# A change to a kernel

A Trainium2 kernel in raw Bass. Each change is traced through the code before it is run; then its result is given, and at the end why.

## The reference

~~~python
import numpy as np
import jax
import jax.numpy as jnp
def _softmax(x, axis=-1):
    return jax.nn.softmax(x, axis=axis)
def _gelu(x):
    return jax.nn.gelu(x, approximate=True)
def _silu(x):
    return jax.nn.silu(x)
def _sigmoid(x):
    return jax.nn.sigmoid(x)
def _layernorm(x, axis=-1, eps=1e-05):
    m = jnp.mean(x, axis=axis, keepdims=True)
    v = jnp.var(x, axis=axis, keepdims=True)
    return (x - m) / jnp.sqrt(v + eps)
def _scatter_add(tgt, idx, src, axis=0):
    return tgt.at[idx].add(src)
def _segment_sum(src, seg, n):
    return jax.ops.segment_sum(src, seg, n)
kernel_name = 'mk_xattn_ffn_d1_seqx_r2_876ec2'
def setup_inputs(seed: int=0):
    np.random.seed(seed)
    _w = jnp.asarray
    def _rec_inputs():
        import jax
        import jax.numpy as jnp
        _rk = jax.random.key(seed)
        x = -0.0002928 + 1 * jax.random.normal(jax.random.fold_in(_rk, 1), (4, 1024, 512), jnp.float32)
        _lenS = 1024 - jax.random.randint(jax.random.fold_in(_rk, 7), (4,), 0, max(1, 1024 // 4) + 1, jnp.int32)
        _lenS2 = 2048 - jax.random.randint(jax.random.fold_in(_rk, 8), (4,), 0, max(1, 2048 // 4) + 1, jnp.int32)
        _ctx_1024P = jax.random.normal(jax.random.fold_in(_rk, 11), (4, 16, 512), jnp.float32)
        _ctx_1024c = jax.random.dirichlet(jax.random.fold_in(_rk, 511), 0.3 * jnp.ones((16,), jnp.float32), (4, 2048))
        _ctx_1024t = jnp.einsum('bsk,bkd->bsd', _ctx_1024c, _ctx_1024P)
        _ctx_1024t = _ctx_1024t * jax.lax.rsqrt(jnp.mean(jnp.square(_ctx_1024t)) + 1e-12) * 0.953939
        ctx_1024 = -1.39393e-06 + 0.999914 * (_ctx_1024t + 0.3 * jax.random.normal(jax.random.fold_in(_rk, 611), (4, 2048, 512), jnp.float32))
        _validS = jnp.arange(1024)[None, :] < _lenS[:, None]
        _validS2 = jnp.arange(2048)[None, :] < _lenS2[:, None]
        _causal = jnp.tril(jnp.ones((1024, 1024), dtype=bool))
        mask_BxS_bf1 = jnp.ones((4, 1024), dtype=bool)
        return (x, ctx_1024, mask_BxS_bf1)
    x, ctx_1024, mask_BxS_bf1 = _rec_inputs()
    def _L0_xattn_setup():
        import jax, jax.numpy as jnp
        import numpy as np
        NUM_HEADS = 16
        TOKEN_DIM = 512
        D_HEAD = TOKEN_DIM // NUM_HEADS
        def masked_softmax(scores, mask):
            scores = jnp.clip(scores, -50.0, 50.0)
            exp_scores = jnp.exp(scores)
            if mask is not None:
                exp_scores = jnp.where(mask, exp_scores, 0.0)
            denom = jnp.sum(exp_scores, axis=-1, keepdims=True)
            denom = jnp.where(denom <= 0.0, 1.0, denom)
            return exp_scores / denom
        key = jax.random.key(seed)
        ks = jax.random.split(key, 8)
        B, Sq, Sk = (2, 1024, 1024)
        scale = 1.0 / np.sqrt(TOKEN_DIM)
        return {'Q': jax.random.normal(ks[0], (B, Sq, TOKEN_DIM), dtype=jnp.float32), 'K': jax.random.normal(ks[1], (B, Sk, TOKEN_DIM), dtype=jnp.float32), 'V': jax.random.normal(ks[2], (B, Sk, TOKEN_DIM), dtype=jnp.float32), 'mask': jnp.ones((B, Sq), dtype=bool), 'W_q': jax.random.normal(ks[3], (TOKEN_DIM, TOKEN_DIM), dtype=jnp.float32) * scale, 'W_k': jax.random.normal(ks[4], (TOKEN_DIM, TOKEN_DIM), dtype=jnp.float32) * scale, 'W_v': jax.random.normal(ks[5], (TOKEN_DIM, TOKEN_DIM), dtype=jnp.float32) * scale, 'W_o': jax.random.normal(ks[6], (TOKEN_DIM, TOKEN_DIM), dtype=jnp.float32) * scale}
    _L0_xattn_all = _L0_xattn_setup()
    _L0_xattn_in = {k: v for k, v in _L0_xattn_all.items() if k in ('W_q', 'W_k', 'W_v', 'W_o')}
    del _L0_xattn_all
    def _L0_ffn_setup():
        import jax, jax.numpy as jnp
        import numpy as np
        INT8_MAX = 127.0
        def _absmax_scale(x, axes):
            amax = jnp.max(jnp.abs(x), axis=axes, keepdims=True)
            return jnp.maximum(amax, 1e-12) / INT8_MAX
        key = jax.random.key(seed)
        k1, k2 = jax.random.split(key)
        lhs = jax.random.normal(k1, (4, 4096, 512), dtype=jnp.float32)
        rhs = jax.random.normal(k2, (512, 512), dtype=jnp.float32)
        return {'lhs': lhs, 'rhs': rhs}
    _L0_ffn_all = _L0_ffn_setup()
    _L0_ffn_in = {k: v for k, v in _L0_ffn_all.items() if k in ('rhs',)}
    del _L0_ffn_all
    return {'x': x, 'ctx_1024': ctx_1024, 'mask_BxS_bf1': mask_BxS_bf1, 'L0_xattn_W_q': _L0_xattn_in['W_q'], 'L0_xattn_W_k': _L0_xattn_in['W_k'], 'L0_xattn_W_v': _L0_xattn_in['W_v'], 'L0_xattn_W_o': _L0_xattn_in['W_o'], 'L0_ffn_rhs': _L0_ffn_in['rhs']}
def reference(x, ctx_1024, mask_BxS_bf1, L0_xattn_W_q, L0_xattn_W_k, L0_xattn_W_v, L0_xattn_W_o, L0_ffn_rhs):
    import jax
    import jax.numpy as jnp
    def _L0_xattn_ref(Q, K, V, mask, W_q, W_k, W_v, W_o):
        import jax, jax.numpy as jnp
        import numpy as np
        NUM_HEADS = 16
        TOKEN_DIM = 512
        D_HEAD = TOKEN_DIM // NUM_HEADS
        def masked_softmax(scores, mask):
            scores = jnp.clip(scores, -50.0, 50.0)
            exp_scores = jnp.exp(scores)
            if mask is not None:
                exp_scores = jnp.where(mask, exp_scores, 0.0)
            denom = jnp.sum(exp_scores, axis=-1, keepdims=True)
            denom = jnp.where(denom <= 0.0, 1.0, denom)
            return exp_scores / denom
        B = Q.shape[0]
        q = (Q @ W_q.T).reshape(B, -1, NUM_HEADS, D_HEAD).transpose(0, 2, 1, 3)
        k = (K @ W_k.T).reshape(B, -1, NUM_HEADS, D_HEAD).transpose(0, 2, 1, 3)
        v = (V @ W_v.T).reshape(B, -1, NUM_HEADS, D_HEAD).transpose(0, 2, 1, 3)
        scores = jnp.einsum('bhqd,bhkd->bhqk', q, k) / np.sqrt(D_HEAD)
        m = mask[:, None, :, None] if mask is not None else None
        attn = masked_softmax(scores, m)
        out = jnp.einsum('bhqk,bhkd->bhqd', attn, v)
        out = out.transpose(0, 2, 1, 3).reshape(B, -1, NUM_HEADS * D_HEAD)
        return out @ W_o.T
    def _L0_ffn_ref(lhs, rhs):
        import jax, jax.numpy as jnp
        import numpy as np
        INT8_MAX = 127.0
        def _absmax_scale(x, axes):
            amax = jnp.max(jnp.abs(x), axis=axes, keepdims=True)
            return jnp.maximum(amax, 1e-12) / INT8_MAX
        lhs_scale = _absmax_scale(lhs, (2,))
        rhs_scale = _absmax_scale(rhs, (0,))
        q_lhs = jnp.clip(jnp.round(lhs / lhs_scale), -INT8_MAX, INT8_MAX).astype(jnp.int8)
        q_rhs = jnp.clip(jnp.round(rhs / rhs_scale), -INT8_MAX, INT8_MAX).astype(jnp.int8)
        acc = jax.lax.dot_general(q_lhs, q_rhs, (((2,), (0,)), ((), ())), preferred_element_type=jnp.int32)
        return acc.astype(jnp.float32) * lhs_scale * rhs_scale
    x = x + _L0_xattn_ref(_layernorm(x, axis=-1), ctx_1024, ctx_1024, mask_BxS_bf1, L0_xattn_W_q, L0_xattn_W_k, L0_xattn_W_v, L0_xattn_W_o)
    x = x + _L0_ffn_ref(_layernorm(x, axis=-1), L0_ffn_rhs)
    return x
_drawn_inputs = setup_inputs
def setup_inputs(seed=0):
    import zlib
    import numpy as np
    out = dict(_drawn_inputs(seed))
    spreads = {}
    factors = {}
    for name, (base, spread) in spreads.items():
        noise = np.random.default_rng([zlib.crc32(name.encode()), seed]).standard_normal(out[name].shape)
        drawn = base * np.exp(spread * noise) if base else spread * noise
        out[name] = jnp.asarray(drawn.astype(out[name].dtype))
    for name, factor in factors.items():
        out[name] = (out[name] * factor).astype(out[name].dtype)
    return out
~~~

## The kernel

This version passes the check below. Parts that the changes do not touch are left out, as marked.

~~~python
import math
from contextlib import ExitStack
import concourse.bass as bass
from concourse import mybir
F32, F32R, BF16, U8, I32 = mybir.dt.float32, mybir.dt.float32r, mybir.dt.bfloat16, mybir.dt.uint8, mybir.dt.int32
ALU, ACT, AX = mybir.AluOpType, mybir.ActivationFunctionType, mybir.AxisListType
B, SQ, SK, D, H = 4, 1024, 2048, 512, 16
DH = D // H
G = 4
P = 128
KC = D // P
QB = 512
KT = SK // P
STEPS = 2 * KT
LAG = 2
RING = 4
CTX_HALF = 256
ROWS = 256
EPS = 1e-5
ROUND = 1.5 * 2 ** 23
CLIP = 50.0
# ... lines 22 to 38 stand in the diff
    2: [("load_raw", 1), ("load_x", 1), ("K", 0, 0), ("stats", 1)], 3: [("apply", 1), ("K", 0, 1)],
    4: [("K", 0, 2)], 5: [("K", 0, 3)], 6: [("N", 0, "k"), ("V", 0, 0, 0)], 7: [("V", 0, 0, 1)], 8: [("X", 1), ("V", 0, 1, 0)], 9: [("V", 0, 1, 1)],
    10: [("split", 1), ("Q", 0)], 11: [("Q", 1)], 12: [("Q", 2)], 13: [("Q", 3)],
    14: [("N", 2, "q"), ("K", 1, 0)], 15: [("K", 1, 1)], 16: [("K", 1, 2)], 17: [("K", 1, 3)],
# ... lines 43 to 49 stand in the diff
        self.prev = prev
        self.more = more
# ... lines 52 to 57 stand in the diff
    def at(self, slot):
        return [p for p in self.plan.get(slot, []) if (self.c if p[0] in STAGE_C else self.a)]
    def pieces(self, slot):
        return [p for p in self.at(slot) if p[0] in PIECES]
    def tiles(self):
        out = []
        for slot in range(STEPS):
            for p in self.pieces(slot):
                if p[0] not in "VO" or p[-1] == 0:
                    out.append(p[:-1] if p[0] in "VO" else p)
        return out
    def nth(self, *tile):
# ... lines 70 to 85 stand in the diff
    "v_loaded0": (0, 16, 0), "v_loaded1": (0, 16, 0), "v_loaded2": (0, 16, 0), "v_loaded3": (0, 16, 0),
    "q_loaded0": (0, 64, 0), "q_loaded1": (0, 64, 0),
    "hi_stored0": (96, 0, 0), "hi_stored1": (96, 0, 0), "lo_stored0": (96, 0, 0), "lo_stored1": (96, 0, 0),
    "v_stored": (64, 0, 0), "o_stored": (0, 64, 0), "y_stored": (0, 0, 32),
    "bound_gathered": (16, 0, 0),
    "denoms_spread": (0, 32, 0), "recips_stored": (0, 32, 0), "recips_loaded": (0, 32, 0),
# ... lines 92 to 104 stand in the diff
    def __init__(self, sems, s, it):
        self.sems, self.it, self.s = sems, it, s
# ... lines 107 to 112 stand in the diff
        eng.sem_inc(self.sems["waits_alone"], 1)
    def wait(self, eng, name, k):
        base = CREDIT + sum(self.per(name, g) * g.n for g in SEGMENTS[:self.s]) + k
        if self.seg is None or self.seg.n == 1:
            if base >= 1:
                eng.wait_ge(self.sems[name], base)
            return
        per = self.per(name, self.seg)
        assert base >= 1, (name, k, self.s)
        eng.wait_ge(self.sems[name], self.it * per + base if per else base)
def program(nc, x, ctxT, mask, wqT, wkT, wvT, woT, rhsT, out):
    es = ExitStack()
    with es:
        def sb(name, shape, dt=F32):
            return es.enter_context(nc.sbuf_tensor(name, shape, dt))
# ... lines 128 to 131 left out
        k_parts = nc.dram_tensor("k_parts", (B * G, 2, P, SK), F32).ap()
        q_parts = nc.dram_tensor("q_parts", (B * G, 2, P, SQ), F32).ap()
        v_parts = nc.dram_tensor("v_parts", (B * G, P, KT, P), F32).ap()
        o_parts = nc.dram_tensor("o_parts", (B * G, 2, P, SQ), F32).ap()
# ... lines 136 to 142 left out
        ones = sb("ones", [P, DH])
# ... lines 144 to 146 left out
        minus_half = sb("minus_half", [P, 1])
# ... lines 148 to 151 left out
        acc = sb("acc", [P, G, QB])
        raw = sb("raw", [P, KC, CTX_HALF])
        ctx_hi = sb("ctx_hi", [P, KC, CTX_HALF], F32R)
        ctx_lo = sb("ctx_lo", [P, KC, CTX_HALF], F32R)
        stage_hi = sb("stage_hi", [P, 2, ROWS], F32R)
        stage_lo = sb("stage_lo", [P, 2, ROWS], F32R)
        v_stage = sb("v_stage", [P, D])
        row_hi = sb("row_hi", [P, KC, ROWS], F32R)
        row_lo = sb("row_lo", [P, KC, ROWS], F32R)
        x_in = sb("x_in", [P, D])
        xr = sb("xr", [P, D])
        normed = sb("normed", [P, D])
# ... lines 164 to 172 stand in the diff
        denoms = sb("denoms", [P, QB])
        sums = sb("sums", [P, QB])
        o_hi = sb("o_hi", [P, QB], F32R)
        den_c = sb("den_c", [P, G * QB // P])
        recip_c = sb("recip_c", [P, G * QB // P])
# ... lines 178 to 193 left out
        dsum = pb("dsum", [P, QB])
        tile = pb("tile", [P, 2, QB])
        names = list(COUNTS)
        sems = {n: sem(n) for n in names}
# ... lines 198 to 232 left out
            t_start.wait_alone(sp, "tile_full", 0)
# ... lines 234 to 310 left out
                nc.vector.tensor_scalar(t_var[:, t:t + 1], t_mean_var[:, t, 1:2], EPS, None, ALU.add).then_inc(ts["var_ready"], 1)
# ... lines 312 to 333 left out
        def last_rows_gpsimd(pool):
            def power(t):
                pool.wait_ge(ts["var_ready"], t + 1)
                nc.gpsimd.tensor_tensor(t_rstd[:, t:t + 1], t_var[:, t:t + 1], minus_half[:, :], ALU.pow).then_inc(ts["rstd_ready"], 1)
            def add(t):
                pool.wait_ge(ts["y_scaled"], t + 1)
                nc.gpsimd.tensor_tensor(t_n[:, t, :], t_n[:, t, :], t_x[:, t, :], ALU.add).then_inc(ts["y_added"], 1)
# ... lines 341 to 346 left out
        def _(sp):
# ... lines 348 to 354 left out
            def load_k(c, j, quarter):
                src = k_parts[bass.ds(j, 1), :, :, quarter * 4 * P:(quarter + 1) * 4 * P]
                for part in range(2):
                    for twice in range(2):
                        at = 64 * twice + 32 * part
                        sp.dma_start(k_stack[at:at + DH, quarter, :, :].bitcast(F32),
                                     src[:, part].rearrange("o (h d) t -> d (o h) t", d=DH)).then_inc(sems[f"k_loaded{quarter}"], 16)
            def load_v(j, quarter):
                sp.dma_start(v_sb[:, 4 * quarter:4 * quarter + 4, :],
                             v_parts[bass.ds(j, 1), :, 4 * quarter:4 * quarter + 4, :].rearrange("o p t n -> p (o t) n")) \
                    .then_inc(sems[f"v_loaded{quarter}"], 16)
            def load_q(j, qb):
                src = q_parts[bass.ds(j, 1), :, :, qb * QB:(qb + 1) * QB]
# ... lines 368 to 373 stand in the diff
                n_tile = {"V": 0}
# ... lines 375 to 387 stand in the diff
                                .then_inc(sems["xr_loaded"], 16)
                        elif kind == "bound":
                            ct.wait_alone(sp, "bound_ready", 1)
                            sp.dma_start(safe_row[:, :], safe[:, :]).then_inc(sems["bound_gathered"], 16)
                        elif kind == "load_raw":
                            ct.wait_alone(sp, "ctx_split", t)
                            sp.dma_start(raw[:, :, :], ctxT[bass.ds(j + G, 1), :, :, t * CTX_HALF:(t + 1) * CTX_HALF].rearrange("o p k t -> p (o k) t")) \
                                .then_inc(sems["raw_loaded"], 16)
                        elif kind == "load_x":
                            ct.wait_alone(sp, "tile_full", seg.nth("X", 0) if t else 0)
# ... lines 398 to 438 left out
                                    .then_inc(sems["o_stored"], 16)
                    for p in seg.pieces(slot):
# ... lines 441 to 443 left out
                        if kind in "KQ":
                            s = stage % 2
                            if kind == "K":
                                m, dst, width, at = p[2], k_parts, CTX_HALF, c * 2 * CTX_HALF + p[1] * CTX_HALF
                            else:
                                m, dst, width, at = p[1], q_parts, ROWS, c * ROWS
# ... lines 450 to 454 left out
                        if kind == "V" and p[3] == 1:
                            n_tile["V"] += 1
                            ct.wait_alone(sp, "v_copied", n_tile["V"])
                            sp.dma_start(v_parts[bass.ds((b + 1) * G, G), :, bass.ds(c * 4 + p[1] * 2 + p[2], 1), :].rearrange("g p o n -> p g (o n)"),
                                         v_stage[:, :].rearrange("p (g n) -> p g n", g=G)).then_inc(sems["v_stored"], 16)
                        if kind == "F":
                            ct.wait_alone(sp, "y_added", p[1] + 1)
                            sp.dma_start(out[bass.ds((j - G) * 2 + p[1], 1), :, :].rearrange("o p d -> p (o d)"), normed[:, :]) \
                                .then_inc(sems["y_stored"], 16)
            for s, seg in enumerate(SEGMENTS):
                if s == 1:
                    first = Counter(sems, s, 0)
                    for n in ("hi_stored0", "hi_stored1", "lo_stored0", "lo_stored1", "v_stored"):
                        first.wait_alone(sp, n, 0)
                    for quarter in range(3):
                        load_k(first, 0, quarter)
# ... lines 471 to 476 stand in the diff
                elif b1 - b0 == 1:
                    with sp.Fori(c0, c1) as c:
# ... lines 479 to 485 stand in the diff
        def _(pe):
            pe.wait_ge(const_made, NCONST)
            for nc_ in range(KC):
# ... lines 489 to 491 left out
                for kc in range(KC):
                    last = nc.tensor.transpose(tile[:, nc_ % 2, 0:QB // 2].bitcast(BF16)[:, kc * P:(kc + 1) * P],
                                               rhs_q8[:, nc_, kc * P:(kc + 1) * P], ident_bf[:, :])
                last.then_inc(rhs_tiles, 1)
            pe.wait_ge(diag_ready, KC)
            for c in range(KC):
                last = nc.tensor.matmul(scores[:, 0, c * P:(c + 1) * P], ones_sq, scale_diag[:, c * P:(c + 1) * P],
# ... lines 499 to 502 left out
            def three_passes(dst, stat, mov, half):
# ... lines 504 to 506 left out
                for n in range(lo, hi):
                    kc, s, m = todo[n]
                    last = nc.tensor.matmul(dst, s(kc), m(kc), start=(n == 0), stop=(n == len(todo) - 1))
                return last
            def body(seg, ct, it):
# ... lines 512 to 535 left out
                def scores_of(n):
                    qb, kt = divmod(n, KT)
# ... lines 538 to 541 left out
                    for pair in range(2):
                        ct.wait(pe, "exp_done", 2 * n + pair - 1)
                        for h in (2 * pair, 2 * pair + 1):
                            last = nc.tensor.matmul(scores[:, h, :], k_stack[:, kt // 4, h, (kt % 4) * P:(kt % 4 + 1) * P],
                                                    q_stack[:, qb, h, :], start=True, stop=True)
                        last.then_inc(sems["scores_full"], 1)
                def sums_of(n):
                    qb, kt = divmod(n % STEPS, KT)
                    if kt == 0:
                        ct.wait(pe, "sums_copied", 2 * (n // STEPS) + qb)
                    if qb == 0 and kt % 4 == 0:
                        ct.wait(pe, f"v_loaded{kt // 4}", 16)
                    ct.wait(pe, "probs_ready", n + 1)
                    for h in range(G):
                        last = nc.tensor.matmul(wsum[DH * h:DH * h + DH, :], v_sb[:, kt, DH * h:DH * h + DH],
                                                probs[:, n % RING, h, :], start=(kt == 0), stop=(kt == KT - 1))
# ... lines 558 to 569 stand in the diff
                        scores_of(slot)
                    for p in seg.pieces(slot):
                        kind = p[0]
                        opening = kind not in "VO" or p[-1] == 0
                        if opening:
                            if e < 2:
                                for n in ("v_copied", "lo_done", "y_scaled", "qT_copied", "norms_read"):
# ... lines 577 to 583 left out
                        if kind == "K":
                            _, hf, m = p
                            ct.wait(pe, "ctx_split", hf + 1)
                            cols = slice(m * P, (m + 1) * P)
                            last = three_passes(tile[:, bank, 0:CTX_HALF],
                                                (lambda kc: w_hi["k"][:, kc, cols], lambda kc: w_lo["k"][:, kc, cols]),
                                                (lambda kc: ctx_hi[:, kc, :], lambda kc: ctx_lo[:, kc, :]), half)
                        elif kind == "V":
                            _, hf, t_, _h = p
                            ct.wait(pe, "ctx_split", hf + 1)
                            rows = slice(t_ * P, (t_ + 1) * P)
                            last = three_passes(tile[:, bank, :],
                                                (lambda kc: ctx_hi[:, kc, rows], lambda kc: ctx_lo[:, kc, rows]),
                                                (lambda kc: w_hi["v"][:, kc, :], lambda kc: w_lo["v"][:, kc, :]), half)
                        elif kind == "X":
                            ct.wait(pe, "xn_ready", p[1] + 1)
                            for kc in range(KC):
                                last = nc.tensor.transpose(tile[:, bank, kc * P:(kc + 1) * P], x_in[:, kc * P:(kc + 1) * P], ident[:, :])
# ... lines 602 to 625 left out
                        else:
                            ct.wait(pe, "qT_copied", p[1] + 1)
                            for kc in range(KC):
                                last = nc.tensor.matmul(tile[:, bank, :], qT[:, kc, :], rhs_q[:, kc, :],
                                                        start=(kc == 0), stop=(kc == KC - 1))
                        if full:
                            last.then_inc(sems["tile_full"], 1)
# ... lines 633 to 637 left out
        def _(act):
# ... lines 639 to 644 left out
            def body(seg, ct, it):
                full = hi = v = t = stage = 0
                for slot in range(STEPS):
                    if seg.b:
                        kt = slot % KT
                        for pair in range(2):
                            ct.wait(act, "scores_full", 2 * slot + pair + 1)
                            if pair == 0 and (seg.prev or slot >= RING):
                                old = slot - RING
                                ct.wait(act, "step_summed", old + 1)
                                oq, ok = divmod(old % STEPS, KT)
                                if ok in seg.added:
                                    ct.wait(act, "add_done", seg.adds * (2 * (old // STEPS) + oq) + seg.adds_to(ok))
                            nc.scalar.activation(probs[:, slot % RING, 2 * pair:2 * pair + 2, :], scores[:, 2 * pair:2 * pair + 2, :],
                                                 ACT.Exp, scale=1.0 / math.sqrt(DH)).then_inc(sems["exp_done"], 1)
                    for p in seg.at(slot):
                        kind = p[0]
                        if kind == "split":
                            hf = p[1]
# ... lines 664 to 670 stand in the diff
                            continue
                        full += 1
                        bank = (full - 1) % 2
                        if kind in "KXQVT":
                            ct.wait(act, "tile_full", full)
                        if kind in "KQ":
                            s, u = stage % 2, stage // 2
                            ct.wait(act, f"hi_stored{s}", 16 * u)
                            ct.wait(act, "lo_done", hi)
                            ct.wait(act, "v_stored", 16 * v)
                            nc.scalar.activation(squares[:, p[-1], :], tile[:, bank, 0:ROWS], ACT.Square).then_inc(sems["squared"], 1)
                            nc.scalar.copy(stage_hi[:, s, :], tile[:, bank, 0:ROWS]).then_inc(sems["hi_done"], 1)
# ... lines 683 to 689 stand in the diff
                        elif kind == "V":
                            ct.wait(act, "v_stored", 16 * v)
                            nc.scalar.copy(v_stage[:, :], tile[:, bank, :]).then_inc(sems["v_copied"], 1)
                            v += 1
                        elif kind == "T":
                            nc.scalar.copy(qT[:, :, :], tile[:, bank, 0:QB // 2].bitcast(BF16).rearrange("p (k t) -> p k t", k=KC)) \
# ... lines 696 to 702 stand in the diff
                            nc.scalar.copy(sums[:, :], wsum[:, :]).then_inc(sems["sums_copied"], 1)
            runs(act, body)
            last_rows_scalar(act)
        @block.vector
        def _(dve):
# ... lines 708 to 712 left out
            nc.vector.memset(ones[:, :], 1.0).then_inc(const_made, 1)
            nc.vector.memset(ones_sq, 1.0).then_inc(const_made, 1)
            nc.vector.memset(minus_half[:, :], -0.5).then_inc(const_made, 1)
# ... lines 716 to 731 left out
            for c in range(KC):
                link(nc.vector.tensor_scalar(rhs_raw[:, c, :], rhs_raw[:, c, :], w_inv[:, c:c + 1], ROUND, ALU.mult, ALU.add))
                nc.vector.tensor_scalar(rhs_q8[:, c, :], rhs_raw[:, c, :], ROUND, None, ALU.subtract).then_inc(rhs8_ready, 1)
            dve.wait_ge(const_made, NCONST)
            for c in range(KC):
                nc.vector.tensor_scalar(scale_diag[:, c * P:(c + 1) * P], ident[:, :], w_scale[:, c:c + 1], None, ALU.mult).then_inc(diag_ready, 1)
            dve.wait_ge(scale_copied, 1)
            dve.wait_ge(mask_done, 1)
            def iteration(seg, ct, it, clip):
                links = adds = full = lo = stage = var = 0
                i_c = it + sum(g.n for g in SEGMENTS[:ct.s] if g.c)
                def link2(ins):
                    nonlocal links
# ... lines 745 to 772 stand in the diff
                            .then_inc(sems["bound_ready"], 1)
                    elif kind == "flag":
                        ct.wait(dve, "bound_gathered", 16)
                        nc.vector.tensor_reduce(all_safe[:, :], safe_row[:, :], AX.X, ALU.min).then_inc(sems["flag_ready"], 1)
# ... lines 777 to 783 stand in the diff
                        nc.vector.tensor_scalar(normed[:, :], normed[:, :], inv_scale[:, 0:1], ROUND, ALU.mult, ALU.add) \
                            .then_inc(sems["rounded"], 1)
# ... lines 786 to 789 left out
                    if kind in "KQ":
                        s, u = stage % 2, stage // 2
                        ct.wait(dve, "hi_done", lo + 1)
                        ct.wait(dve, f"lo_stored{s}", 16 * u)
                        nc.vector.tensor_tensor(stage_lo[:, s, :], tile[:, bank, 0:ROWS], stage_hi[:, s, :].bitcast(F32), ALU.subtract) \
                            .then_inc(sems["lo_done"], 1)
                        stage += 1
                        lo += 1
                    elif kind == "X":
                        ct.wait(dve, "hi_done", lo + 1)
                        cols = slice(t * P, (t + 1) * P)
                        nc.vector.tensor_tensor(row_lo[:, :, cols], tile[:, bank, :].rearrange("p (k t) -> p k t", k=KC),
                                                row_hi[:, :, cols].bitcast(F32), ALU.subtract).then_inc(sems["lo_done"], 1)
                        lo += 1
                    elif kind == "O":
                        link2(nc.vector.tensor_copy(mask_cur[:, :], mask_f[:, bass.ds(i_c * 2 + t, 1)]))
                        ct.wait(dve, "tile_full", full)
                        ct.wait(dve, "xr_loaded", 16 * (t + 1))
# ... lines 808 to 814 stand in the diff
                        ct.wait(dve, "norms_read", t + 1 if seg.b else (1, 3, 2)[t])
                        col = slice(0, 1) if p[2] == "k" else slice(1, 2)
                        link2(nc.vector.tensor_tensor(norms[:, col], norms[:, col], norm[:, :], ALU.max))
                    elif kind == "F":
                        ct.wait(dve, "tile_full", full)
                        nc.vector.scalar_tensor_tensor(normed[:, :], tile[:, bank, :], row_scale[:, 0:1], rhs_scale[:, :], ALU.mult, ALU.mult) \
                            .then_inc(sems["y_scaled"], 1)
                for slot in range(STEPS):
# ... lines 823 to 825 left out
                    if seg.b:
                        ct.wait(dve, "exp_done", 2 * slot + 2)
                        if clip:
                            nc.vector.tensor_scalar(probs[:, slot % RING, :, :], probs[:, slot % RING, :, :], hi_exp, lo_exp, ALU.min, ALU.max) \
                                .then_inc(sems["probs_ready"], 1)
                        else:
                            dve.sem_inc(sems["probs_ready"], 1)
                        qb, kt = divmod(slot, KT)
                        if kt in seg.added[1:]:
                            first = kt == seg.added[1]
# ... lines 836 to 841 left out
                            nc.vector.tensor_tensor(acc[:, :, :], other, probs[:, slot % RING, :, :], ALU.add).then_inc(sems["add_done"], 1)
# ... lines 843 to 846 left out
                            nc.vector.reciprocal(recip_c[:, :], den_c[:, :]).then_inc(sems["recips_ready"], 1)
# ... lines 848 to 865 left out
        def _(pool):
# ... lines 867 to 870 left out
                                    base=0, pattern=[[-1, P]], channel_multiplier=1)
            nc.gpsimd.affine_select(out=ident_bf[:, :], in_=ident_bf[:, :], compare_op=ALU.not_equal, fill=1.0,
# ... lines 873 to 887 stand in the diff
                    nc.gpsimd.tensor_tensor(o_hi[:, :], sums[:, :], denoms[:, :], ALU.mult).then_inc(sems["attn_normed"], 1)
                    nc.gpsimd.tensor_tensor(sums[:, :], sums[:, :], denoms[:, :], ALU.mult).then_inc(sems["attn_normed"], 1)
                    ct.wait(pool, "attn_normed", 2 * k)
# ... lines 891 to 900 stand in the diff
                    for first, k, on in ((0, 0, seg.prev), (KT, 1, seg.b)):
                        if on and slot == first + 8:
# ... lines 903 to 926 left out
~~~

## The check

Each version is built for the chip and then run in the instruction-level simulator with its race detector on. The run must end, and the outputs must be finite and agree with the reference within bounds. A version can fail by a data race, a semaphore race, a deadlock, NaN or inf, wrong values, a read of memory that it has not written, or a refusal by the build. The simulator fills memory that was never written with NaN and refuses most reads of bytes that still belong to an earlier tile.

## Change 1, to the kernel above

~~~diff
--- before.py
+++ after.py
@@ -22,17 +22,17 @@
 SAFE_NORMS = 0.96 * CLIP * CLIP * DH
 CREDIT = 1
 BOTH = {
-    0: [("load_orows",), ("load_xr", 0), ("load_raw", 0), ("load_x", 0)],
-    2: [("split", 0)],
-    3: [("O", 0, 0)], 4: [("O", 0, 1)],
-    5: [("quant", 0), ("K", 0, 0)], 6: [("load_raw", 1), ("K", 0, 1)], 7: [("K", 0, 2)], 8: [("K", 0, 3)],
-    9: [("N", 0, "k"), ("V", 0, 0, 0)], 10: [("V", 0, 0, 1), ("T", 0)], 11: [("V", 0, 1, 0), ("stats", 0)],
-    12: [("V", 0, 1, 1), ("F", 0), ("apply", 0)], 13: [("split", 1), ("load_xr", 1)],
-    14: [("O", 1, 0)], 15: [("O", 1, 1)],
-    16: [("X", 0), ("K", 1, 0), ("quant", 1)], 17: [("load_x", 1), ("K", 1, 1)], 18: [("K", 1, 2)],
-    19: [("K", 1, 3), ("stats", 1)], 20: [("N", 1, "k"), ("T", 1), ("V", 1, 0, 0), ("apply", 1)], 21: [("V", 1, 0, 1), ("X", 1)],
-    22: [("F", 1), ("Q", 0)], 23: [("Q", 1)], 24: [("Q", 2)], 25: [("Q", 3)],
-    26: [("N", 2, "q"), ("V", 1, 1, 0)], 27: [("V", 1, 1, 1)], 28: [("bound",)], 30: [("flag",)],
+    0: [("load_xr", 0), ("load_raw", 0), ("load_x", 0), ("O", 0, 0)], 1: [("O", 0, 1)],
+    2: [("split", 0)], 3: [("quant", 0)],
+    4: [("load_raw", 1), ("K", 0, 0)], 5: [("whole", 0), ("K", 0, 1)], 6: [("K", 0, 2)], 7: [("T", 0), ("K", 0, 3)],
+    8: [("N", 0, "k"), ("V", 0, 0, 0)], 9: [("V", 0, 0, 1), ("F", 0), ("stats", 0)], 10: [("V", 0, 1, 0), ("apply", 0)],
+    11: [("V", 0, 1, 1), ("X", 0)],
+    12: [("split", 1), ("load_xr", 1), ("load_x", 1)],
+    13: [("O", 1, 0)], 14: [("O", 1, 1), ("stats", 1)],
+    15: [("K", 1, 0), ("apply", 1)], 16: [("K", 1, 1), ("quant", 1)], 17: [("K", 1, 2), ("X", 1)], 18: [("K", 1, 3), ("whole", 1)],
+    19: [("N", 1, "k"), ("Q", 0)], 20: [("T", 1), ("Q", 1)], 21: [("Q", 2)], 22: [("F", 1), ("Q", 3)],
+    23: [("N", 2, "q"), ("V", 1, 0, 0)], 24: [("V", 1, 0, 1)], 25: [("V", 1, 1, 0)], 26: [("V", 1, 1, 1)],
+    27: [("bound",)], 28: [("next_orows",)], 29: [("flag",)],
 }
 ALONE = {
     0: [("load_raw", 0), ("load_x", 0), ("split", 0), ("stats", 0)], 1: [("apply", 0), ("X", 0)],
@@ -43,7 +43,8 @@
     18: [("N", 1, "k"), ("V", 1, 0, 0)], 19: [("V", 1, 0, 1), ("bound",)], 20: [("V", 1, 1, 0)], 21: [("V", 1, 1, 1), ("flag",)],
 }
 PIECES = "KVXQOTFN"
-STAGE_C = ("O", "T", "F", "load_orows", "load_xr", "quant")
+STAGE_C = ("O", "T", "F", "next_orows", "load_xr", "quant", "whole")
+DIRECT = (4, 8)
 class Segment:
     def __init__(self, a, b, c, prev, more, batches, parts, direct=()):
         self.a, self.b, self.c = a, b, c
@@ -52,6 +53,7 @@
         self.batches, self.parts = batches, parts
         self.n = (batches[1] - batches[0]) * (parts[1] - parts[0])
         self.plan = BOTH if b else ALONE
+        assert all(kt < KT - RING for kt in direct)
         self.direct = direct
         self.added = [kt for kt in range(KT) if kt not in direct]
         self.adds = len(self.added) - 1
@@ -70,16 +72,19 @@
         return self.tiles().index(tile) + 1
     def adds_to(self, kt):
         return max(self.added.index(kt), 1) if kt in self.added else None
-DIRECT4, DIRECT7 = (3, 7, 11, 15), (2, 4, 6, 9, 11, 13, 15)
 SEGMENTS = [
     Segment(1, 0, 0, 0, 0, (-1, 0), (0, 4)),
-    Segment(1, 1, 0, 0, 1, (0, 1), (0, 1), DIRECT4),
-    Segment(1, 1, 0, 1, 1, (0, 1), (1, 4), DIRECT4),
-    Segment(1, 1, 1, 1, 1, (1, 3), (0, 4), DIRECT4),
-    Segment(0, 1, 1, 1, 1, (3, 4), (0, 3), DIRECT4),
-    Segment(0, 1, 1, 1, 0, (3, 4), (3, 4), DIRECT4),
-    Segment(0, 0, 0, 1, 0, (4, 5), (0, 1), DIRECT4),
+    Segment(1, 1, 0, 0, 1, (0, 1), (0, 1)),
+    Segment(1, 1, 0, 1, 1, (0, 1), (1, 4)),
+    Segment(1, 1, 1, 1, 1, (1, 3), (0, 4)),
+    Segment(0, 1, 1, 1, 1, (3, 4), (0, 1), DIRECT),
+    Segment(0, 1, 1, 1, 1, (3, 4), (1, 3), DIRECT),
+    Segment(0, 1, 1, 1, 0, (3, 4), (3, 4), DIRECT),
+    Segment(0, 0, 0, 1, 0, (4, 5), (0, 1)),
 ]
+for before, segment in zip(SEGMENTS, SEGMENTS[1:]):
+    segment.direct_before = before.direct
+    assert segment.n == 1 or not segment.prev or segment.direct == before.direct
 COUNTS = {
     "x_loaded": (32, 0, 0), "raw_loaded": (32, 0, 0), "orows_loaded": (0, 0, 32), "xr_loaded": (0, 0, 32),
     "k_loaded0": (0, 64, 0), "k_loaded1": (0, 64, 0), "k_loaded2": (0, 64, 0), "k_loaded3": (0, 64, 0),
@@ -92,13 +97,13 @@
     "scores_full": (0, 64, 0), "step_summed": (0, 32, 0), "acc_summed": (0, 2, 0),
     "tile_full": (21, 0, 6),
     "squared": (12, 0, 0),
-    "exp_done": (0, 64, 0), "hi_done": (14, 0, 0), "v_copied": (4, 0, 0), "qT_copied": (0, 0, 2),
+    "exp_done": (0, 64, 0), "ctx_hi_done": (2, 0, 0), "hi_done": (14, 0, 0), "v_copied": (4, 0, 0), "qT_copied": (0, 0, 2),
     "denoms_copied": (0, 2, 0), "sums_copied": (0, 2, 0),
     "norms_read": (3, 0, 0), "bound_ready": (1, 0, 0), "flag_ready": (1, 0, 0),
-    "probs_ready": (0, 32, 0), "add_done": (0, 2 * (KT - 1 - len(DIRECT4)), 0), "lo_done": (14, 0, 0), "recips_ready": (0, 2, 0),
+    "probs_ready": (0, 32, 0), "add_done": (0, None, 0), "ctx_split": (2, 0, 0), "lo_done": (14, 0, 0), "recips_ready": (0, 2, 0),
     "dve_chain": (7, 0, 14), "var_ready": (2, 0, 2), "xn_ready": (2, 0, 0),
     "x1_done": (0, 0, 2), "rounded": (0, 0, 2), "q8_ready": (0, 0, 2), "y_scaled": (0, 0, 2),
-    "ctx_hi_done": (2, 0, 0), "ctx_split": (2, 0, 0), "rstd_ready": (2, 0, 2), "y_added": (0, 0, 2),
+    "rstd_ready": (2, 0, 2), "y_added": (0, 0, 2),
     "attn_normed": (0, 4, 0), "attn_split": (0, 2, 0),
 }
 class Counter:
@@ -107,6 +112,8 @@
         self.seg = SEGMENTS[s] if s < len(SEGMENTS) else None
     def per(self, name, seg):
         a, b, c = COUNTS[name]
+        if name == "add_done":
+            b = 2 * seg.adds
         return a * seg.a + b * seg.b + c * seg.c
     def wait_alone(self, eng, name, k):
         self.wait(eng, name, k)
@@ -164,9 +171,9 @@
         q8 = sb("q8", [P, D], BF16)
         qT = sb("qT", [P, KC, P], BF16)
         stats = sb("stats", [P, 6])
-        mean_var = sb("mean_var", [P, 2])
-        var_eps = sb("var_eps", [P, 1])
-        rstd = sb("rstd", [P, 1])
+        mean_var = sb("mean_var", [P, 2, 2])
+        var_eps = sb("var_eps", [P, 2])
+        rstd = sb("rstd", [P, 2])
         amax = sb("amax", [P, 1])
         row_scale = sb("row_scale", [P, 1])
         inv_scale = sb("inv_scale", [P, 1])
@@ -368,6 +375,11 @@
                 for r in range(4):
                     sp.dma_start(q_stack[DH * r:DH * r + DH, qb, :, :].bitcast(F32),
                                  src[:, r // 2].rearrange("o (h d) t -> d (o h) t", d=DH)).then_inc(sems[f"q_loaded{qb}"], 16)
+            def load_orows(ct, b, c):
+                for part, dst in ((0, row_hi), (1, row_lo)):
+                    sp.dma_start(dst[:, :, :].bitcast(F32),
+                                 o_parts[bass.ds((b - 1) * G, G), part, :, bass.ds(c * ROWS, ROWS)].rearrange("g p t -> p g t")) \
+                        .then_inc(sems["orows_loaded"], 16)
             def iteration(seg, ct, b, c):
                 j = b * G + c
                 seen_hi = seen = stage = 0
@@ -375,13 +387,10 @@
                 for slot in range(STEPS):
                     for p in seg.at(slot):
                         kind, t = p[0], p[-1]
-                        if kind == "load_orows":
-                            ct.wait_alone(sp, "tile_full", 0)
-                            ct.wait_alone(sp, "o_stored", -32)
-                            for part, dst in ((0, row_hi), (1, row_lo)):
-                                sp.dma_start(dst[:, :, :].bitcast(F32),
-                                             o_parts[bass.ds((b - 1) * G, G), part, :, bass.ds(c * ROWS, ROWS)].rearrange("g p t -> p g t")) \
-                                    .then_inc(sems["orows_loaded"], 16)
+                        if kind == "next_orows" and seg.more:
+                            ct.wait_alone(sp, "tile_full", seg.nth("Q", 3) if seg.a else seg.nth("O", 1))
+                            ct.wait_alone(sp, "o_stored", 32)
+                            load_orows(ct, *((b + 1, 0) if isinstance(c, int) and c == G - 1 else (b, c + 1)))
                         elif kind == "load_xr":
                             ct.wait_alone(sp, "y_added", t)
                             sp.dma_start(xr[:, :], x[bass.ds((j - G) * 2 + t, 1), :, :].rearrange("o p d -> p (o d)")) \
@@ -471,6 +480,11 @@
                         if quarter == 0:
                             load_q(0, 0)
                         load_v(0, quarter)
+                if seg.c and not SEGMENTS[s - 1].c:
+                    first = Counter(sems, s, 0)
+                    first.wait_alone(sp, "tile_full", 0)
+                    first.wait_alone(sp, "o_stored", -32)
+                    load_orows(first, seg.batches[0], 0)
                 (b0, b1), (c0, c1) = seg.batches, seg.parts
                 if seg.n == 1:
                     iteration(seg, Counter(sems, s, 0), b0, c0)
@@ -479,7 +493,7 @@
                         iteration(seg, Counter(sems, s, c - c0 if c0 else c), b0, c)
                 else:
                     with sp.Fori(b0, b1) as b:
-                        with sp.Fori(c0, c1) as c:
+                        for c in range(G):
                             iteration(seg, Counter(sems, s, (b - b0) * G + c), b, c)
             last_rows_sync(sp)
         @block.tensor
@@ -558,12 +572,13 @@
                     if kt in seg.direct:
                         for h in range(G):
                             last = nc.tensor.matmul(dsum[DH * h:DH * h + DH, :], ones[:, :], probs[:, n % RING, h, :],
-                                                    start=(kt == seg.direct[0]), stop=(kt == KT - 1))
+                                                    start=(kt == seg.direct[0]), stop=False)
                     last.then_inc(sems["step_summed"], 1)
-                    if kt == seg.added[-1]:
+                    if kt == KT - 1:
                         ct.wait(pe, "add_done", seg.adds * (2 * (n // STEPS) + qb + 1))
                         for h in range(G):
-                            last = nc.tensor.matmul(dsum[DH * h:DH * h + DH, :], ones[:, :], acc[:, h, :], start=False, stop=False)
+                            last = nc.tensor.matmul(dsum[DH * h:DH * h + DH, :], ones[:, :], acc[:, h, :],
+                                                    start=not (seg.direct_before if n < 0 else seg.direct), stop=True)
                         last.then_inc(sems["acc_summed"], 1)
                 for slot in range(STEPS):
                     if seg.b:
@@ -664,7 +679,7 @@
                             ct.wait(act, "raw_loaded", 16 * (hf + 1))
                             ct.wait(act, "tile_full", seg.nth("V", 0, 1) if hf else 0)
                             nc.scalar.copy(ctx_hi[:, :, :], raw[:, :, :]).then_inc(sems["ctx_hi_done"], 1)
-                        if kind == "quant":
+                        if kind == "whole":
                             ct.wait(act, "rounded", p[1] + 1)
                             nc.scalar.activation(q8[:, :], normed[:, :], ACT.Copy, bias=-ROUND).then_inc(sems["q8_ready"], 1)
                         if kind not in PIECES or kind in "VO" and p[-1] == 0:
@@ -683,7 +698,7 @@
                             stage += 1
                             hi += 1
                         elif kind == "X":
-                            ct.wait(act, "tile_full", seg.nth("O", 1) if seg.c else 0)
+                            ct.wait(act, "tile_full", seg.nth("O", p[1]) if seg.c else 0)
                             nc.scalar.copy(row_hi[:, :, p[1] * P:(p[1] + 1) * P],
                                            tile[:, bank, :].rearrange("p (k t) -> p k t", k=KC)).then_inc(sems["hi_done"], 1)
                             hi += 1
@@ -696,7 +711,7 @@
                                 .then_inc(sems["qT_copied"], 1)
                     for first, k, on in ((0, 0, seg.prev), (KT, 1, seg.b)):
                         if on and slot == first + 1:
-                            ct.wait(act, "step_summed", KT * k)
+                            ct.wait(act, "acc_summed", k)
                             ct.wait(act, "attn_normed", 2 * (k - 1))
                             nc.scalar.copy(denoms[:, :], dsum[:, :]).then_inc(sems["denoms_copied"], 1)
                             ct.wait(act, "o_stored", 32 * (k - 1))
@@ -745,28 +760,28 @@
                     links += 1
                     ins.then_inc(sems["dve_chain"], 1)
                     ct.wait(dve, "dve_chain", links)
-                def layer_stats(src):
+                def layer_stats(src, u):
                     nonlocal var
                     link2(nc.vector.bn_stats(stats[:, :], src))
                     dve.sem_inc(sems["waits_alone"], 1)
-                    link2(nc.vector.bn_aggr(mean_var[:, :], stats[:, :]))
+                    link2(nc.vector.bn_aggr(mean_var[:, u, :], stats[:, :]))
                     ct.wait(dve, "rstd_ready", var)
-                    nc.vector.tensor_scalar(var_eps[:, :], mean_var[:, 1:2], EPS, None, ALU.add).then_inc(sems["var_ready"], 1)
+                    nc.vector.tensor_scalar(var_eps[:, u:u + 1], mean_var[:, u, 1:2], EPS, None, ALU.add).then_inc(sems["var_ready"], 1)
                     var += 1
                 lo_exp, hi_exp = math.exp(-CLIP), math.exp(CLIP)
                 def row_work(p):
                     nonlocal full, stage, lo
                     kind, t = p[0], p[1] if len(p) > 1 else 0
-                    if kind == "split" and not seg.b:
+                    if kind == "split":
                         ct.wait(dve, "ctx_hi_done", t + 1)
                         nc.vector.tensor_tensor(ctx_lo[:, :, :], raw[:, :, :], ctx_hi[:, :, :].bitcast(F32), ALU.subtract) \
                             .then_inc(sems["ctx_split"], 1)
                     elif kind == "stats":
                         ct.wait(dve, "x_loaded", 16 * (t + 1))
-                        layer_stats(x_in[:, :])
+                        layer_stats(x_in[:, :], 0)
                     elif kind == "apply":
                         ct.wait(dve, "rstd_ready", var)
-                        nc.vector.tensor_scalar(x_in[:, :], x_in[:, :], mean_var[:, 0:1], rstd[:, 0:1], ALU.subtract, ALU.mult) \
+                        nc.vector.tensor_scalar(x_in[:, :], x_in[:, :], mean_var[:, 0, 0:1], rstd[:, 0:1], ALU.subtract, ALU.mult) \
                             .then_inc(sems["xn_ready"], 1)
                     elif kind == "bound":
                         nc.vector.tensor_scalar(safe[:, :], norms[:, 0:1], norms[:, 1:2], SAFE_NORMS, ALU.mult, ALU.is_le) \
@@ -777,7 +792,7 @@
                     elif kind == "quant":
                         ct.wait(dve, "rstd_ready", var)
                         ct.wait(dve, "y_stored", 16 * t)
-                        link2(nc.vector.tensor_scalar(normed[:, :], xr[:, :], mean_var[:, 0:1], rstd[:, 0:1], ALU.subtract, ALU.mult))
+                        link2(nc.vector.tensor_scalar(normed[:, :], xr[:, :], mean_var[:, 1, 0:1], rstd[:, 1:2], ALU.subtract, ALU.mult))
                         link2(nc.vector.tensor_reduce(amax[:, :], normed[:, :], AX.X, ALU.max, apply_absolute_value=True))
                         link2(nc.vector.tensor_scalar(row_scale[:, :], amax[:, :], 1e-12, 1.0 / 127.0, ALU.max, ALU.mult))
                         link2(nc.vector.reciprocal(inv_scale[:, :], row_scale[:, :]))
@@ -808,7 +823,7 @@
                         nc.vector.scalar_tensor_tensor(xr[:, :], tile[:, bank, :], mask_cur[:, 0:1], xr[:, :], ALU.mult, ALU.add) \
                             .then_inc(sems["x1_done"], 1)
                         ct.wait(dve, "x1_done", t + 1)
-                        layer_stats(xr[:, :])
+                        layer_stats(xr[:, :], 1)
                     elif kind == "N":
                         ct.wait(dve, "tile_full", full)
                         nc.vector.tensor_reduce(norm[:, :], tile[0:H, bank, 0:ROWS], AX.X, ALU.max).then_inc(sems["norms_read"], 1)
@@ -873,15 +888,11 @@
                                     base=0, pattern=[[-1, P]], channel_multiplier=1).then_inc(const_made, 1)
             def body(seg, ct, it):
                 var = 0
-                def split_ctx(hf):
-                    ct.wait(pool, "ctx_hi_done", hf + 1)
-                    nc.gpsimd.tensor_tensor(ctx_lo[:, :, :], raw[:, :, :], ctx_hi[:, :, :].bitcast(F32), ALU.subtract) \
-                        .then_inc(sems["ctx_split"], 1)
-                def power():
+                def power(u):
                     nonlocal var
                     var += 1
                     ct.wait(pool, "var_ready", var)
-                    nc.gpsimd.tensor_tensor(rstd[:, :], var_eps[:, :], minus_half[:, :], ALU.pow).then_inc(sems["rstd_ready"], 1)
+                    nc.gpsimd.tensor_tensor(rstd[:, u:u + 1], var_eps[:, u:u + 1], minus_half[:, :], ALU.pow).then_inc(sems["rstd_ready"], 1)
                 def normalise(k):
                     ct.wait(pool, "recips_loaded", 16 * k)
                     ct.wait(pool, "sums_copied", k)
@@ -891,10 +902,8 @@
                     nc.gpsimd.tensor_tensor(sums[:, :], sums[:, :], o_hi[:, :].bitcast(F32), ALU.subtract).then_inc(sems["attn_split"], 1)
                 for slot in range(STEPS):
                     for p in seg.at(slot):
-                        if p[0] == "split" and seg.b:
-                            split_ctx(p[1])
                         if p[0] == "stats" or p[0] == "O" and p[2] == 1:
-                            power()
+                            power(0 if p[0] == "stats" else 1)
                         if p[0] == "F":
                             ct.wait(pool, "y_scaled", p[1] + 1)
                             nc.gpsimd.tensor_tensor(normed[:, :], normed[:, :], xr[:, :], ALU.add).then_inc(sems["y_added"], 1)
~~~

### Trace

1. Hunks in order.
 - `BOTH` is re-timed. `load_orows` becomes `next_orows` at slot 28, "whole" is split from "quant", X 0 moves ahead of O 1, and V half 1 follows Q.
 - `STAGE_C` and `DIRECT = (4, 8)` are set, with an assert on `direct`.
 - `SEGMENTS` is re-cut and gains `direct_before`.
 - `COUNTS` reorders names; `add_done` is counted in `per`.
 - `mean_var`, `var_eps` and `rstd` get two columns.
 - SP gains `load_orows`, a prologue load before the first c segment, and a Python loop over c.
 - PE: the `acc` matmul closes `dsum` at kt 15.
 - ACT waits `acc_summed` and splits "whole" off; X waits for its own O.
 - DVE takes every split. Pool loses it, and `power(u)` picks a column.

2. Segment asserts. KT - RING = 12, and 4 and 8 are below it. Segments with n > 1 and prev are (0,1)x(1,4), (1,3)x(0,4) and (3,4)x(1,3); each has the `direct` of the one before it. `direct_before` is missing only on segment 0, whose `b` and `prev` are 0. These hold.

3. Does `add_done` stay consistent where `direct` changes, from () to (4,8)? ACT at slot 0 has old = -4, oq = 1, ok = 12, so the wait is `seg.adds * (-1) + adds_to(12)`. With (4,8): -13 + 10 = -3. In the old segment's terms: -15 + 12 = -3. The same three adds are outstanding. For n = -1 PE waits `adds * (-2 + 1 + 1)` = 0, meaning all earlier adds. Totals come from `per`, which uses each segment's own `adds`. Consistent.

4. `dsum` groups. With `direct` empty, the acc matmul starts each h at kt 15 with start=True; each h covers partitions 32h to 32h+31, one quadrant, and the Trainium skill's PSUM page says the clear reaches the bank only in quadrants written. With (4,8), start falls at kt 4, kt 8 accumulates, and acc accumulates with start=False. For n < 0 the flag follows `direct_before`, also right in the final segment, whose own `direct` is empty.

5. Can ACT read `dsum` or `wsum` early? It now waits `acc_summed` k. That increment sits on the acc matmul, issued after step 15's `wsum` matmul; the TensorE page says MATMULs complete in program order, so both are final. For slot 17, k = 1: one increment in this iteration, n = 15. For slot 1, k = 0: all earlier ones. Does anything overwrite `dsum` before that copy? PE's kt 0 waits `sums_copied`, issued by ACT after `denoms`. Closed.

6. Can slot 17 lock up? DVE's first add of qb 1 (kt 1) reuses `acc`; its guard is among left-out lines. PE's n = 15 needs `probs_ready` 16 and `add_done` 15 (13 with (4,8)), both from DVE slot 15. X 1 on PE needs "apply" 1, from slot 15 of the plan. No arrow points back to DVE's add in slot 17.

7. `row_hi`/`row_lo` sharing. X 0 (slot 11) now writes columns 0:128 before O 1 (slots 13, 14) reads. ACT waits `seg.nth("O", p[1])`, so X 0 only follows O 0. O's operand lines are left out; a 128-row output tile t fits columns t*128 onward, which X 0 leaves alone for t = 1. DVE's `row_lo` write follows `hi_done`, so it inherits the wait.

8. Prefetch counts. Prologue: one load of 32. Iterations with `more`: 8 + 1 + 2 = 11; the last c iteration loads none. That is 12 loads for 12 c iterations, matching 32 per c. An iteration's load cannot be counted for its own O: it waits Q 3's `tile_full` (O 1's where a = 0), after PE has passed that O. The same wait protects `row_hi` from being overwritten under Q.

9. Is the DRAM source written in time? For (b, 3) the next load is `o_parts[b*G..]`, columns 0:256, inside qb 0. `o_stored` 32 in iteration (b,3) means its own qb 0 is stored, since the previous iteration's qb 1 completes the 64 per earlier iteration. For c = 2 the columns 512:768 are qb 1, which was stored during iteration (b,0) and is covered by the wait at (b,1). For the loop with symbolic c (1, 2), `c + 1` gives 2, 3. For python c = 3, b + 1 = 2 or 3. Right rows.

10. Could SP at slot 28 wait for a store it issues later? Pool normalises qb 0 at slot KT + 8 = 24. The SP line that issues the store is left out, so a slot past 28 cannot be excluded; printed lines show four slots of room.

11. Layer statistics. Pool order: O 0 (slot 1), stats 0 (9), O 1 (14), stats 1 (14). DVE's plan order is the same, so `var` is 1, 2, 3, 4 on both sides. Quant 0 at slot 3 reads column 1 after 1; apply 0 at slot 10 reads column 0 after 2; apply 1 and quant 1 after 4. O 1 between apply 0 and apply 1 touches column 1 only. `stats` itself is chained by `link2`. `dve_chain`: O 3 and quant 4, times two, is 14; a: 4 + 3 = 7.

12. Split on DVE. `ctx_hi_done` t + 1 comes from ACT, which for half 1 waits V 0 1's `tile_full` (slot 11) before slot 12; half 0 waits all earlier tiles. PE's reads of `ctx_lo` are therefore finished. `raw` is reloaded only after `ctx_split`. Legal operands: the non-b branch already used this instruction.

13. `squares`: N 1 and Q 0 now share slot 19. Does ACT overwrite `squares[:, 0]` while N 1 reads? ACT waits Q 0's `tile_full`; PE issues Q 0 after N 1, so N 1 is finished.

14. FFN chain. `normed`: quant 0 slot 3, whole slot 5, T slot 7, F slot 9; quant 1 at 16 waits `y_stored` 16, issued at slot 9. `q8` rewritten by whole 1 follows `rounded` 2, which follows F 0. Pool adds F before power(0) in slot 9, and DVE does F before stats. `load_x` 1 at slot 12 waits X 0 (slot 11); `load_xr` 1 waits `y_added` 1.

15. Iteration order: lo counts before Q are 4 + 1 + 4 + 1 = 10, as in the old plan; N order is still 0, 1, 2, matching `t + 1`. Last K, Q and V slots move earlier (18, 22, 26), so the last K, Q and V stores needed by later loads are issued no later.

16. Weighing: every printed wait matches its increment. The riskiest new access is the prefetch DMA into `row_hi`, closed by `ct.wait_alone(sp, "tile_full", seg.nth("Q", 3) ...)` and `o_stored` 32. The remaining exposure is the unseen slot of the SP store, which would show as a deadlock. The forecast is a pass.

Verdict before the run: it passes the check (chance of passing: 77 in 100).

### Result

The version passed the check.

## Why change 1 passed

A near version gave wrong values:

~~~text
output 0 (4, 1024, 512): relative error 8.258e-02 (under 2e-2 is asked for); farthest at (0, 688, 443): 92.79236602783203 for 64.17855834960938
~~~

From that version to this one:

~~~diff
--- before.py
+++ after.py
@@ -172,7 +172,7 @@
         qT = sb("qT", [P, KC, P], BF16)
         stats = sb("stats", [P, 6])
-        mean_var = sb("mean_var", [P, 2])
-        var_eps = sb("var_eps", [P, 1])
-        rstd = sb("rstd", [P, 1])
+        mean_var = sb("mean_var", [P, 2, 2])
+        var_eps = sb("var_eps", [P, 2])
+        rstd = sb("rstd", [P, 2])
         amax = sb("amax", [P, 1])
         row_scale = sb("row_scale", [P, 1])
@@ -761,11 +761,11 @@
                     ins.then_inc(sems["dve_chain"], 1)
                     ct.wait(dve, "dve_chain", links)
-                def layer_stats(src):
+                def layer_stats(src, u):
                     nonlocal var
                     link2(nc.vector.bn_stats(stats[:, :], src))
                     dve.sem_inc(sems["waits_alone"], 1)
-                    link2(nc.vector.bn_aggr(mean_var[:, :], stats[:, :]))
+                    link2(nc.vector.bn_aggr(mean_var[:, u, :], stats[:, :]))
                     ct.wait(dve, "rstd_ready", var)
-                    nc.vector.tensor_scalar(var_eps[:, :], mean_var[:, 1:2], EPS, None, ALU.add).then_inc(sems["var_ready"], 1)
+                    nc.vector.tensor_scalar(var_eps[:, u:u + 1], mean_var[:, u, 1:2], EPS, None, ALU.add).then_inc(sems["var_ready"], 1)
                     var += 1
                 lo_exp, hi_exp = math.exp(-CLIP), math.exp(CLIP)
@@ -779,8 +779,8 @@
                     elif kind == "stats":
                         ct.wait(dve, "x_loaded", 16 * (t + 1))
-                        layer_stats(x_in[:, :])
+                        layer_stats(x_in[:, :], 0)
                     elif kind == "apply":
                         ct.wait(dve, "rstd_ready", var)
-                        nc.vector.tensor_scalar(x_in[:, :], x_in[:, :], mean_var[:, 0:1], rstd[:, 0:1], ALU.subtract, ALU.mult) \
+                        nc.vector.tensor_scalar(x_in[:, :], x_in[:, :], mean_var[:, 0, 0:1], rstd[:, 0:1], ALU.subtract, ALU.mult) \
                             .then_inc(sems["xn_ready"], 1)
                     elif kind == "bound":
@@ -793,5 +793,5 @@
                         ct.wait(dve, "rstd_ready", var)
                         ct.wait(dve, "y_stored", 16 * t)
-                        link2(nc.vector.tensor_scalar(normed[:, :], xr[:, :], mean_var[:, 0:1], rstd[:, 0:1], ALU.subtract, ALU.mult))
+                        link2(nc.vector.tensor_scalar(normed[:, :], xr[:, :], mean_var[:, 1, 0:1], rstd[:, 1:2], ALU.subtract, ALU.mult))
                         link2(nc.vector.tensor_reduce(amax[:, :], normed[:, :], AX.X, ALU.max, apply_absolute_value=True))
                         link2(nc.vector.tensor_scalar(row_scale[:, :], amax[:, :], 1e-12, 1.0 / 127.0, ALU.max, ALU.mult))
@@ -824,5 +824,5 @@
                             .then_inc(sems["x1_done"], 1)
                         ct.wait(dve, "x1_done", t + 1)
-                        layer_stats(xr[:, :])
+                        layer_stats(xr[:, :], 1)
                     elif kind == "N":
                         ct.wait(dve, "tile_full", full)
@@ -889,9 +889,9 @@
             def body(seg, ct, it):
                 var = 0
-                def power():
+                def power(u):
                     nonlocal var
                     var += 1
                     ct.wait(pool, "var_ready", var)
-                    nc.gpsimd.tensor_tensor(rstd[:, :], var_eps[:, :], minus_half[:, :], ALU.pow).then_inc(sems["rstd_ready"], 1)
+                    nc.gpsimd.tensor_tensor(rstd[:, u:u + 1], var_eps[:, u:u + 1], minus_half[:, :], ALU.pow).then_inc(sems["rstd_ready"], 1)
                 def normalise(k):
                     ct.wait(pool, "recips_loaded", 16 * k)
@@ -904,5 +904,5 @@
                     for p in seg.at(slot):
                         if p[0] == "stats" or p[0] == "O" and p[2] == 1:
-                            power()
+                            power(0 if p[0] == "stats" else 1)
                         if p[0] == "F":
                             ct.wait(pool, "y_scaled", p[1] + 1)
~~~

The place that could most easily have broken is the layer statistics of row tile 1. In the new `BOTH`, slot 14 holds `("O", 1, 1), ("stats", 1)`, and `("quant", 1)` stands at slot 16. `O` computes the statistics of `xr`, `stats` then computes those of `x_in`, and quant reads the `xr` pair afterwards. Separate columns keep that right: `layer_stats(xr[:, :], 1)`, `layer_stats(x_in[:, :], 0)`, `power(0 if p[0] == "stats" else 1)`, and quant's `mean_var[:, 1, 0:1], rstd[:, 1:2]`.

The near version has one column. The semaphores still order every access, so there is no race, but quant 1 normalises `xr` with the mean and rstd of `x_in`. That is finite and wrong. The message fits: row 688 is 2 * 256 + 176, so it lies in part 2, row tile 1 (176 is at least 128), of batch 0, whose row work runs in a segment with both `a` and `c`. Tile 0 is unaffected, because quant 0 (slot 3) precedes stats 0 (slot 9).

Before the change one column sufficed: quant 1 stood at slot 16 and stats 1 at slot 19. The deciding rule comes from the code: a buffer must keep its value until its last reader.

On a chip. No chip run of this version is shown, and a pass in the simulator leaves that open.

The trace in hindsight. The forecast was right. Step 11 decided it: it lists O 1 and stats 1 both in slot 14 and quant 1 reading after all four, though it states column 1 only for quant 0. It names only the milder overlap, O 1 between apply 0 and apply 1, and does not say that stats 1 would overwrite what quant 1 reads, which is what the near run shows. Step 16 named the prefetch DMA as the riskiest access instead.

Recounted: 13 adds give -13 + 10 = -3, 15 give -15 + 12 = -3; 11 prefetches plus 1 make 12.

Steps 6, 7 and 10 rested partly on left-out lines. The pass settles, for the simulator, step 10's doubt about the slot of the SP store and step 6's about the guard on `acc`.

To carry over. When a re-timed schedule moves one producer of a shared statistics buffer between another producer and its reader, check which value the reader gets, because waits that order every access do not protect the value.
